# A change to a kernel

A Trainium2 kernel in raw Bass. Each change is traced through the code before it is run; then its result is given, and at the end why.

## The inputs

The reference program's inputs, by name, type and shape:

~~~text
L0_attn_hidden_states: float32 [8, 256, 256]
L0_attn_Wq: float32 [2048, 256]
L0_attn_Wk: float32 [2048, 256]
L0_attn_Wv: float32 [4096, 256]
L0_attn_Wo: float32 [256, 4096]
L0_attn_Wq_conv: float32 [2048, 128, 4]
L0_attn_bq_conv: float32 [2048]
L0_attn_Wk_conv: float32 [2048, 128, 4]
L0_attn_bk_conv: float32 [2048]
L0_attn_Wg: float32 [16, 256]
L0_attn_bg: float32 [16]
L0_attn_Wb: float32 [16, 256]
L0_attn_bb: float32 [16]
L0_ffn_gate_w: float32 [256, 7]
L0_ffn_expert_bias: float32 [7]
L0_ffn_shared_w1: float32 [1, 256, 256]
L0_ffn_shared_w2: float32 [1, 128, 256]
L0_ffn_routed_w1: float32 [7, 256, 256]
L0_ffn_routed_w2: float32 [7, 128, 256]
L1_attn_w_qkv: float32 [768, 256]
L1_attn_w_swiglu: float32 [2048, 256]
L1_attn_w_out: float32 [256, 1024]
L1_ffn_gate_w: float32 [8, 256]
L1_ffn_w1: float32 [8, 176, 256]
L1_ffn_w2: float32 [8, 176, 256]
L1_ffn_w3: float32 [8, 256, 176]
L1_ffn_sw1: float32 [352, 256]
L1_ffn_sw2: float32 [352, 256]
L1_ffn_sw3: float32 [256, 352]
L2_attn_wq: float32 [256, 256]
L2_attn_bq: float32 [256]
L2_attn_wk: float32 [256, 256]
L2_attn_bk: float32 [256]
L2_attn_wv: float32 [256, 256]
L2_attn_bv: float32 [256]
L2_attn_wo: float32 [256, 256]
L2_attn_bo: float32 [256]
L2_ffn_Wsh_up: float32 [2, 256, 128]
L2_ffn_Wsh_down: float32 [2, 128, 256]
L2_ffn_Wrt_up: float32 [16, 256, 128]
L2_ffn_Wrt_down: float32 [16, 128, 256]
L2_ffn_W_router: float32 [256, 16]
L3_attn_Wq: float32 [16, 256]
L3_attn_Wk: float32 [16, 256]
L3_attn_Wog: float32 [256, 256]
L3_attn_Wig: float32 [256, 256]
L3_attn_g_weight: float32 [256]
L3_ffn_W_router: float32 [8, 256]
L3_ffn_W_sgate: float32 [1, 256]
L3_ffn_Ws_gate_up: float32 [256, 1408]
L3_ffn_Ws_down: float32 [704, 256]
L3_ffn_We_gate_up: float32 [8, 256, 352]
L3_ffn_We_down: float32 [8, 176, 256]
~~~

## The kernel

This version passes the check below. Parts that the changes do not touch are left out, as marked.

~~~python
import concourse.bass as bass
from concourse import mybir
from contextlib import ExitStack
F32 = mybir.dt.float32
F32R = mybir.dt.float32r
BF16 = mybir.dt.bfloat16
I32 = mybir.dt.int32
F16 = mybir.dt.float16
ACT = mybir.ActivationFunctionType
ALU = mybir.AluOpType
AX = mybir.AxisListType
P = 128
B, S, D = 8, 256, 256
T = B * S
NT = T // P
KC = D // P
W = 512
# ... lines 18 to 29 left out
PIECES = 4
# ... lines 31 to 35 left out
PAIR_COL = HEAD_COLS
# ... lines 37 to 57 left out
        self.J, self.act, self.scale = J, act, scale
        self.cols = 2 * KC * P + D
class Sparse:
    def __init__(self, E, F, J, pre, act, gated, router):
        self.E, self.F, self.J, self.pre, self.act, self.gated, self.router = E, F, J, pre, act, gated, router
        self.ups = 2 if gated else 1
        self.cols = self.ups * KC * P + D
# ... lines 65 to 69 left out
        self.base = J * self.cols
        self.width = self.base + E * self.ecols
        self.pieces = J + E * self.per
        self.blocks = (2 * T + E * (P - 1)) // P
        self.steps = NW * J
        self.early = pre * J
        self.late = self.steps - self.early
        self.slots = self.paced()
    def added_in(self, w):
        return max(0, (w + 1) * self.J - self.early)
# ... lines 80 to 92 left out
class Stage:
    def __init__(self, kind, name, before, tailed):
        self.kind, self.name = kind, name
        self.f = FFNS[name] if kind == 'ffn' else None
        self.m = MOES[name] if kind == 'moe' else None
        self.tailed, self.next = tailed, None
        self.routed = kind == 'moe' or name == 'L0'
        self.router = self.m.router if self.m else 0
        (self.pieces, self.steps, self.ln, self.tr, self.l0, self.moe, self.rt, self.added, self.blocks, self.xd, self.gates) = before
# ... lines 102 to 110 left out
FFNW = max(_f.J * _f.cols for _f in FFNS.values())
EXPERTS = NW * L0_E
EARLY_UPS = 2 * len(SHIFTS) + NW
RAW_SLOTS, RAW_COLS = 4, 768
MOEW = max(_m.width for _m in MOES.values())
MAXB = max(_m.blocks for _m in MOES.values())
NBP = 48
# ... lines 118 to 123 stand in the diff
def build(nc, d, out):
    with ExitStack() as ctx:
        def size_of(shape, dt):
            n = 2 if dt in (BF16, F16) else 4
            for s in shape[1:]:
                n *= s
            return -(-n // 64) * 64
        class Region:
            def __init__(self, lo, hi):
                self.hi, self.at = hi, lo
            def put(self, name, shape, dt=F32):
                t = nc.alloc_sbuf_tensor_at(name, shape, dt, offset=self.at)
                self.at += size_of(shape, dt)
                assert self.at <= self.hi, (name, self.at - self.hi)
# ... lines 138 to 162 left out
        IOH = main.put('IOH', [P, P], F16)
        IDH = main.put('IDH', [P, NT], F16)
# ... lines 165 to 169 left out
        IDX = main.put('IDX', [P, NBP], I32)
        EBI = main.put('EBI', [1, NBP], I32)
# ... lines 172 to 207 left out
        SGS = r.put('SGS', [P, 2, W])
        SHH = r.put('SHH', [P, 2, W], F32R)
        SHL = r.put('SHL', [P, 2, W], F32R)
# ... lines 211 to 225 left out
        AHOT = r2.put('AHOT', [P, 2, CHUNK, NBP], F16)
        BHOT = r2.put('BHOT', [P, 2, CHUNK, P], F16)
        HOT = r2.put('HOT', [P, CHUNK, NBP], F16)
# ... lines 229 to 232 left out
        POS = r.put('POS', [P, 2 * NT])
        PBI = r.put('PBI', [P, 2 * NT], I32)
        LOH, BLH = (r.put(n, [P, 2 * NT], F16) for n in ('LOH', 'BLH'))
# ... lines 236 to 255 left out
        HWH = r.put('HWH', [P, 2, ALL_COLS], F32R)
        HWL = r.put('HWL', [P, 2, ALL_COLS], F32R)
# ... lines 258 to 342 left out
        dyo = nc.dram_tensor('dyo', [NBP * P, D], F32).ap()
        def sem(name):
            return ctx.enter_context(nc.semaphore(name))
# ... lines 346 to 352 left out
        ln_var, ln_sd, ln_rs = sem('ln_var'), sem('ln_sd'), sem('ln_rs')
        xn_ready, turned, xt_hi, xt_lo = sem('xn_ready'), sem('turned'), sem('xt_hi'), sem('xt_lo')
        logits, lg_sb = sem('logits'), sem('lg_sb')
        l0_made, l0_sigmoid, l0_turned, l0_copied, sg_done = (sem(n) for n in (
            'l0_made', 'l0_sigmoid', 'l0_turned', 'l0_copied', 'sg_done'))
# ... lines 358 to 363 stand in the diff
        y_in = [sem(f'y_in{i}') for i in range(YGS // 2)]
        b_turned, b_xhi, b_xlo, b_up, b_act, b_hid, b_hturned, b_hhi, b_hlo, b_down, b_kept = (sem(n) for n in (
            'b_turned', 'b_xhi', 'b_xlo', 'b_up', 'b_act', 'b_hid', 'b_hturned', 'b_hhi', 'b_hlo', 'b_down', 'b_kept'))
        flags, nflags = sem('flags'), sem('nflags')
        up_done, act_done, prod_done, h_done = sem('up_done'), sem('act_done'), sem('prod_done'), sem('h_done')
        hh_done, h_ready, down_done = sem('hh_done'), sem('h_ready'), sem('down_done')
# ... lines 370 to 397 left out
        pieces = steps = ln = tr = l0 = moe = rt = added = blocks = xd = gates = 0
        for s in STAGES:
            kind, _, name = s.partition(':')
            tailed = len(stages) and stages[-1].kind == 'moe' and kind in ('moe', 'attn1', 'attn2')
            st = Stage(kind, name, (pieces, steps, ln, tr, l0, moe, rt, added, blocks, xd, gates), tailed)
            if tailed:
                stages[-1].next = st
            if kind == 'ffn':
                pieces += st.f.J
                steps += NW * st.f.J
# ... lines 408 to 410 left out
            if kind == 'moe':
                pieces += st.m.pieces
                steps += st.m.steps
                gates += st.m.steps * st.m.gated
                moe += 1
# ... lines 416 to 441 left out
        step = Steps()
        def f32(ap):
            return ap.bitcast(F32)
# ... lines 445 to 460 left out
        def tables_vector(dve):
            dve.wait_ge(ld_c, 112)
            nc.vector.tensor_copy(TRB[:, :, :], MCR[:, 0:2 * P].rearrange('p (n m) -> p n m', n=2)).then_inc(consts, 1)
            nc.vector.tensor_copy(IOH[:, :], MCR[:, 2 * P:3 * P]).then_inc(consts, 1)
# ... lines 465 to 477 left out
            nc.vector.tensor_tensor(RWS[:, :, :, 16:32], RWR[:, :, :, :], f32(RWS[:, :, :, 0:16]), ALU.subtract).then_inc(consts, 1)
        def twice(a):
            return a[:, :].rearrange('p (m t) -> p m t', m=2)
        def front_moments(dve, st, g):
            tiles, part = tiles_of(g)
# ... lines 483 to 511 left out
        def front_norm(act, st, g):
            act.wait_ge(ln_rs, GROUPS * st.ln + g + 1)
            if st.tailed and g:
                act.wait_ge(turned, st.tr * HALF + 2 * g)
                if st.kind == 'moe':
                    act.wait_ge(xn_out, 16 * (GROUPS * st.moe + g))
# ... lines 518 to 593 left out
        def pair_low(dve, o, n, p):
            dve.wait_ge(xt_hi, n * HALF + p + 1)
            part = slice(p * 2 * P, (p + 1) * 2 * P)
            nc.vector.tensor_tensor(XTL[:, :, part], o[:, :].rearrange('p (k t) -> p k t', k=KC), f32(XTH[:, :, part]),
                                    ALU.subtract).then_inc(xt_lo, 1)
# ... lines 599 to 655 left out
        def route0_vector(dve, st):
            dve.wait_ge(r_logits, HALF * (st.rt + 1))
            nc.vector.tensor_tensor(LG[:, :, 0:8], bank[4][:, 0:NT * 16].rearrange('p (t e) -> p t e', e=16)[:, :, 0:8],
                                    EB[:, :].unsqueeze(1).to_broadcast([P, NT, 8]), ALU.add).then_inc(l0_made, 1)
# ... lines 660 to 665 left out
            for half in range(2):
                tiles = slice(8 * half, 8 * half + 8)
                nc.vector.tensor_copy(SCW[:, tiles, :].rearrange('p t (e r) -> p t e r', r=16),
                                      CB[:, tiles, 0:L0_E].unsqueeze(3).to_broadcast([P, 8, L0_E, 16])).then_inc(l0_made, 1)
        def search0_flags(dve, st, n):
# ... lines 671 to 676 left out
            nc.vector.tensor_scalar(FLG[:, :], CNT[:, :], float(L0_CAP), None, ALU.is_ge).then_inc(flags, 1)
        def search0_least(dve, st, n):
# ... lines 679 to 682 left out
            if n == len(SHIFTS) - 1:
                nc.vector.tensor_copy(LOW[:, :], LO[:, :].to_broadcast([112, P])).then_inc(l0_made, 1)
        def keep0_flags(dve, st):
# ... lines 686 to 690 left out
            nc.vector.tensor_tensor(EQ[:, 1, :, :], score, least, ALU.is_equal).then_inc(l0_made, 1)
# ... lines 692 to 710 left out
        def up_tensor(pe, st, j, a, tok):
            ff = st.f
            pe.wait_ge(w_ready, st.pieces + j + 1)
# ... lines 714 to 718 left out
        def down_tensor(st, j, a, first, final, low=6):
# ... lines 720 to 726 left out
        def round_tensor(pe, st, i):
            ff = st.f
            before = at(nc.tensor, i, ff.J, st.steps)
            for j in range(ff.J):
                up_tensor(pe, st, j, j % 2, at(nc.tensor, i, W, 0)).then_inc(up_done, 1)
                if j:
                    pe.wait_ge(h_ready, before + j)
# ... lines 734 to 736 left out
        def last_down(pe, st, count):
            pe.wait_ge(h_ready, count)
            down_tensor(st, st.f.J - 1, (st.f.J - 1) % 2, False, True)
        def round_scalar(act, st, i):
            ff = st.f
            before = at(nc.scalar, i, ff.J, st.steps)
            for j in range(ff.J):
# ... lines 744 to 748 left out
                nc.scalar.activation(HH[:, j % 2, :], HF[:, j % 2, :], ACT.Copy).then_inc(hh_done, 1)
        def round_vector(dve, st, i):
            ff = st.f
            before = at(nc.vector, i, ff.J, st.steps)
            for j in range(ff.J):
# ... lines 754 to 761 left out
                dve.wait_ge(hh_done, before + (j + 1))
                nc.vector.tensor_tensor(HL[:, LOW_SLOT[a], :], HF[:, a, :], f32(HH[:, a, :]), ALU.subtract).then_inc(h_ready, 1)
        def add_result(st, tile, low=6):
# ... lines 765 to 777 left out
        def aft_vector(dve, st):
            rounds(dve, round_vector, st)
            dve.wait_ge(down_done, st.steps + NW * st.f.J)
# ... lines 781 to 785 left out
        def l0_tensor(pe, st):
            front_tensor(pe, st)
            def up(s):
                w, j = (s, 0) if s < NW else expert_of(s - NW)
                if s >= 2:
                    pe.wait_ge(h_done, st.steps + s - 1)
                up_tensor(pe, st, j, s % 2, w * W).then_inc(up_done, 1)
            def shared_out(w):
                pe.wait_ge(h_ready, st.steps + w + 1)
# ... lines 795 to 797 left out
            def down(i):
# ... lines 799 to 805 left out
                pe.wait_ge(h_ready, st.steps + NW + i + 1)
# ... lines 807 to 828 left out
        def l0_scalar(act, st):
            front_scalar(act, st)
            route0_scalar(act, st)
            def silu(s):
                act.wait_ge(up_done, st.steps + s + 1)
                nc.scalar.activation(GS[:, s % 2, :], bank[s % 2][:, :], ACT.Silu).then_inc(act_done, 1)
            def shared_high(w):
                if w >= 2:
                    act.wait_ge(down_done, st.steps + w - 1)
                act.wait_ge(h_done, st.steps + w + 1)
                nc.scalar.activation(HH[:, w % 2, :], HF[:, w % 2, :], ACT.Copy).then_inc(hh_done, 1)
            def high(i):
                w, j = expert_of(i)
                act.wait_ge(down_done, st.steps + NW + max(i - 2, 0))
                act.wait_ge(h_done, st.steps + NW + i + 1)
                nc.scalar.activation(HH[:, i % 3, :], HID[:, j - 1, w * W:(w + 1) * W], ACT.Copy).then_inc(hh_done, 1)
# ... lines 845 to 867 left out
        def l0_pool(pool, st):
            for i in range(EXPERTS):
                w, j = expert_of(i)
                pool.wait_ge(h_ready, st.steps + NW + i)
                pool.wait_ge(down_done, st.steps + NW + max(i - 2, 0))
                pool.wait_ge(hh_done, st.steps + NW + i + 1)
                nc.gpsimd.tensor_tensor(HL[:, LOW_SLOT[i % 3], :], HID[:, j - 1, w * W:(w + 1) * W], f32(HH[:, i % 3, :]),
                                        ALU.subtract).then_inc(h_ready, 1)
        def l0_vector(dve, st):
            front_vector(dve, st)
            route0_vector(dve, st)
            def product(s):
                w, j = (s, 0) if s < NW else expert_of(s - NW)
                o = HID[:, j - 1, w * W:(w + 1) * W] if j else HF[:, s % 2, :]
                dve.wait_ge(act_done, st.steps + s + 1)
                nc.vector.tensor_tensor(o, GS[:, s % 2, :], bank[2 + s % 2][:, :], ALU.mult).then_inc(h_done, 1)
            def shared_low(w):
                if w >= 2:
                    dve.wait_ge(down_done, st.steps + w - 1)
                dve.wait_ge(hh_done, st.steps + w + 1)
                nc.vector.tensor_tensor(HL[:, LOW_SLOT[w % 2], :], HF[:, w % 2, :], f32(HH[:, w % 2, :]), ALU.subtract).then_inc(h_ready, 1)
            def shared_in(w):
                dve.wait_ge(down_done, st.steps + w + 1)
                add_result(st, w * (W // P)).then_inc(shared_done, 1)
            def added(i):
                w, j = expert_of(i)
                dve.wait_ge(down_done, st.steps + NW + i + 1)
# ... lines 895 to 937 left out
        def moe_logits(pe, st, p):
# ... lines 939 to 942 left out
            for k in range(KC):
                x = slice(p * 2 * P, (p + 1) * 2 * P)
# ... lines 945 to 959 left out
        def shared_up(pe, st, s):
            m = st.m
            w, j = divmod(s, m.J)
            if w == 0:
                pe.wait_ge(w_ready, st.pieces + j + 1)
            for u in range(m.ups):
                for k in range(KC):
                    col = j * m.cols + (u * KC + k) * P
# ... lines 968 to 970 left out
        def shared_down(pe, st, s):
            m = st.m
            w, j = divmod(s, m.J)
            col = j * m.cols + m.cols - D
            pe.wait_ge(h_ready, st.steps + s + 1)
            if j == 0 and st.added + w:
                pe.wait_ge(shared_added, st.added + w)
            for u in range(W // P):
                hid = slice(u * P, (u + 1) * P)
                last = mm3(bank[6 + u // 2][:, (u % 2) * D:(u % 2 + 1) * D],
                           (SHH[:, s % 2, hid], SHL[:, s % 2, hid]), (MWH[:, col:col + D], MWL[:, col:col + D]),
                           j == 0 and u % 2 == 0, j == m.J - 1 and u % 2 == 1)
            last.then_inc(down_done, 1)
        def moe_prefix(pe, st):
            n = st.m.E * NT
            counted = MB[:, 0:st.m.E, :].rearrange('p e t -> p (e t)')
            pe.wait_ge(routed, 4 * st.moe + 2)
            nc.tensor.matmul(bank[COUNT][:, 0:n], TRB[:, 0, :], counted, start=True, stop=True)
            nc.tensor.matmul(bank[COUNT][:, 256:256 + n], TRB[:, 1, :], counted, start=True, stop=True).then_inc(r_prefix, 1)
# ... lines 990 to 995 stand in the diff
            last.then_inc(r_hot_read, 1)
        def moe_tensor(pe, st):
            m = st.m
            F2 = m.ups * m.F
            if not st.tailed:
                front_tensor(pe, st)
            for s in range(m.early):
# ... lines 1003 to 1013 left out
            if m.early == 6:
                moe_inverse(pe, st, 2)
            shared_down(pe, st, m.early - 1)
            if m.early == 6:
# ... lines 1018 to 1028 left out
            def up(b, col):
# ... lines 1030 to 1033 left out
                for k in range(KC):
                    part = bass.ds(col + k * (m.piece if m.gated else P), F2)
                    x = slice(k * P, (k + 1) * P)
# ... lines 1037 to 1058 left out
            pe.wait_ge(routed, 4 * st.moe + 3)
            pe.wait_ge(w_ready, st.pieces + m.pieces)
            cols = []
# ... lines 1062 to 1096 left out
        def shared_scalar(act, st, s):
            a = s % 2
            act.wait_ge(up_done, st.steps + s + 1)
            nc.scalar.activation(SGS[:, a, :], bank[a][:, :], st.m.act).then_inc(act_done, 1)
            if st.m.gated:
                act.wait_ge(h_done, st.gates + s + 1)
            else:
                act.wait_ge(act_done, st.steps + s + 1)
            nc.scalar.activation(SHH[:, a, :], SGS[:, a, :], ACT.Copy).then_inc(hh_done, 1)
        def piece_of(m, j):
            return (j * m.cols, m.cols) if j < m.J else (m.base + (j - m.J) * m.piece, m.piece)
        def pieces_by(m, s):
            return m.pieces if s == m.early else max(min(m.J, 4), -(-m.pieces * s // m.early))
        def pieces_high(act, st, lo, hi):
            for j in range(lo, hi):
                n = st.pieces + j
                at_, cols = piece_of(st.m, j)
                act.wait_ge(raw_in[n % RAW_SLOTS], 16 * (n // RAW_SLOTS + 1))
                nc.scalar.activation(MWH[:, at_:at_ + cols], RAW[:, n % RAW_SLOTS, 0:cols], ACT.Copy).then_inc(w_hi, 1)
        def moe_scalar(act, st):
# ... lines 1117 to 1121 left out
            act.wait_ge(routed, 4 * st.moe + 1)
            if m.E + 1 == 9 and st.name == 'L3':
                nc.scalar.activation(SGT[:, :].unsqueeze(2), bank[LOGIT][:, 0:256].rearrange('p (t e) -> p t e', e=16)[:, :, 8:9], ACT.Sigmoid).then_inc(sg_done, 1)
                act.wait_ge(sg_done, st.moe - 3)
                nc.scalar.activation(SGT[:, :], SGT[:, :], ACT.Copy, scale=0.5)
            nc.scalar.activation(ME[:, :, 0:m.E], ML1[:, :, 0:m.E], ACT.Exp).then_inc(r_exp, 1)
            act.wait_ge(xn_out, 16 * GROUPS * (st.moe + 1))
# ... lines 1129 to 1158 left out
            for k in range(m.front_of(GROUPS - 1) + (4 if nx else 1)):
                if k < m.late:
                    shared_scalar(act, st, m.early + k)
                for g in range(GROUPS if nx else 0):
# ... lines 1163 to 1169 left out
                    if k == done + 1:
                        front_norm(act, nx, g)
                        if nx.kind == 'moe':
# ... lines 1173 to 1175 left out
        def moe_best(st, which):
# ... lines 1177 to 1181 left out
            order = ORD[:, 0:E].unsqueeze(1).to_broadcast([P, NT, E])
            step(nc.vector.tensor_reduce(most, src, AX.X, ALU.max))
            step(nc.vector.tensor_tensor(hot, src, most.unsqueeze(2).to_broadcast([P, NT, E]), ALU.is_ge))
            step(nc.vector.tensor_tensor(hot, hot, order, ALU.mult))
            step(nc.vector.tensor_reduce(first, hot, AX.X, ALU.max))
            step(nc.vector.tensor_tensor(hot, hot, first.unsqueeze(2).to_broadcast([P, NT, E]), ALU.is_equal))
        def moe_shift(dve, st):
# ... lines 1189 to 1192 left out
            nc.vector.tensor_tensor(ML1[:, :, 0:E], lg, MS[:, 0, :].unsqueeze(2).to_broadcast([P, NT, E]), ALU.subtract).then_inc(routed, 1)
        def moe_first(dve, st):
            E = st.m.E
            me = ME[:, :, 0:E]
            dve.wait_ge(r_exp, st.moe + 1)
            step(nc.vector.tensor_reduce(MS[:, 1, :], me, AX.X, ALU.add))
            step(nc.vector.reciprocal(MS[:, 1, :], MS[:, 1, :]))
            step(nc.vector.scalar_tensor_tensor(me, me, 0.5, MS[:, 1, :].unsqueeze(2).to_broadcast([P, NT, E]), ALU.mult, ALU.mult))
# ... lines 1201 to 1206 left out
        def moe_places(dve, st):
# ... lines 1208 to 1210 left out
            dve.wait_ge(r_prefix, st.moe + 1)
            step(nc.vector.tensor_tensor_scan(flat(SCN), flat(RST), bank[COUNT][:, 256:256 + E * NT], 0.0, ALU.mult, ALU.add))
            some = PRD[:, 0, 0:E, :]
            step(nc.vector.tensor_tensor(some, SCN[:, 0:E, NT - 1:NT].to_broadcast([P, E, NT]),
                                         M128[:, :].unsqueeze(1).to_broadcast([P, E, NT]), ALU.is_gt))
            step(nc.vector.tensor_reduce(NBL[:, 0:E], some, AX.X, ALU.add))
            step(nc.vector.tensor_tensor_scan(CBE[:, 0:E], ONE16[:, 0:E], NBL[:, 0:E], 0.0, ALU.mult, ALU.add))
            step(nc.vector.tensor_tensor(EBE[:, 0:E], CBE[:, 0:E], NBL[:, 0:E], ALU.subtract))
            step(nc.vector.tensor_tensor(SCN[:, 0:E, :], SCN[:, 0:E, :], totals, ALU.subtract))
            step(nc.vector.tensor_tensor(SCN[:, 0:E, :], SCN[:, 0:E, :], before, ALU.add))
            step(nc.vector.scalar_tensor_tensor(SCN[:, 0:E, :], EBE[:, 0:E].unsqueeze(2).to_broadcast([P, E, NT]), float(P),
                                                SCN[:, 0:E, :], ALU.mult, ALU.add))
        def moe_slots(dve, st):
            E = st.m.E
            step(nc.vector.tensor_tensor(PRD[:, :, :, 0:E], MM[:, :, :, 0:E],
                                         SCN[:, 0:E, :].rearrange('p e t -> p t e').unsqueeze(1).to_broadcast([P, 2, NT, E]), ALU.mult))
            step(nc.vector.tensor_reduce(POS[:, :].rearrange('p (c t) -> p c t', c=2), PRD[:, :, :, 0:E], AX.X, ALU.add))
# ... lines 1228 to 1234 stand in the diff
            tiles = slice(c * CHUNK % NT, c * CHUNK % NT + CHUNK)
            if c >= 2:
# ... lines 1237 to 1246 stand in the diff
            step(nc.vector.tensor_tensor(ebc, IOH[0:1, 0:NBP].unsqueeze(2).to_broadcast([1, NBP, m.E]),
                                         CBE[0:1, 0:m.E].unsqueeze(1).to_broadcast([1, NBP, m.E]), ALU.is_ge))
            step(nc.vector.tensor_reduce(EBF[:, :], ebc, AX.X, ALU.add))
            ecols, base = (SIZES[0:1, 2 * m.router + i:2 * m.router + i + 1].to_broadcast([1, NBP]) for i in range(2))
            step(nc.vector.scalar_tensor_tensor(EBF[:, :], EBF[:, :], float(m.E - 1), ecols, ALU.min, ALU.mult))
            nc.vector.tensor_tensor(EBI[:, :], EBF[:, :], base, ALU.add).then_inc(routed, 1)
# ... lines 1253 to 1270 stand in the diff
                o = bank[6 + q][:, :].rearrange('p (t d) -> p t d', t=2)
                tile = w * (W // P) + 2 * q
                if st.name == 'L3':
                    for t in range(2):
                        x = X[:, tile + t, :]
# ... lines 1276 to 1280 left out
        def combine(dve, st, t, c):
            n = NT * st.moe + t
# ... lines 1283 to 1291 left out
                nc.vector.scalar_tensor_tensor(x, weighted, W12[:, 1, t:t + 1], x, ALU.mult, ALU.add).then_inc(x_done, 1)
        def moe_vector(dve, st):
            m = st.m
            if not st.tailed:
                front_vector(dve, st)
# ... lines 1297 to 1303 stand in the diff
                    moe_second(dve, st)
                if s == 1:
                    moe_places(dve, st)
                if s == 2:
                    moe_slots(dve, st)
# ... lines 1309 to 1316 left out
                if s == (5 if m.early == 6 else 7):
                    moe_index(dve, st)
            shared_add(dve, st, m.pre - 1)
            def low(b):
                n = st.blocks + b
                dve.wait_ge(b_xhi, n + 1)
                nc.vector.tensor_tensor(GL[:, b % DEEP, :], bank[X_BANK[b % 2]][:, 0:D], f32(GH[:, b % DEEP, :]),
                                        ALU.subtract).then_inc(b_xlo, 1)
# ... lines 1325 to 1327 left out
            def hidden_low(b):
                dve.wait_ge(b_hhi, st.blocks + b + 1)
                nc.vector.tensor_tensor(HTL[0:m.hid, b % DEEP, 0:m.HC, :],
                                        bank[TURNED_BANK[b % 2]][0:m.hid, 0:m.HC * P].rearrange('p (c t) -> p c t', t=P),
                                        f32(HTH[0:m.hid, b % DEEP, 0:m.HC, :]), ALU.subtract).then_inc(b_hlo, 1)
# ... lines 1333 to 1348 left out
            for k in range(m.front_of(GROUPS - 1) + (3 if nx else 1)):
                tiles = [t for t in range(NT) if k == m.slot_of(t)]
                if k < m.late:
                    shared_product(dve, st, m.early + k)
                for g in range(GROUPS if nx else 0):
                    done = m.front_of(g)
                    if k == done + 1:
                        front_deviations(dve, nx, g)
                    if k == done + 2:
                        front_low(dve, nx, 2 * g)
                        front_low(dve, nx, 2 * g + 1)
# ... lines 1360 to 1366 stand in the diff
                for t in tiles:
                    combine(dve, st, t, 1)
# ... lines 1369 to 1385 stand in the diff
                n = st.blocks + b
                if n >= XGS:
                    pool.wait_ge(b_turned, n - XGS + 1)
                nc.gpsimd.indirect_dma_start(MXG[:, n % XGS, :], None, dxn, bass.IndirectOffsetOnAxis(ap=IDX[:, b:b + 1], axis=0)
                                             ).then_inc(x_in[n % XGS], 16)
            last = st.blocks + m.blocks
            for i in range(3):
                pool.wait_ge(y_out[i], 16 * ((last - i + 2) // 3))
            for t in range(NT):
                if t >= YGS // 2:
                    pool.wait_ge(x_done, st.xd + t - YGS // 2 + 1)
                for c in range(2):
                    i = 2 * (NT * st.moe + t) + c
                    nc.gpsimd.indirect_dma_start(YG[:, i % YGS, :], None, dyo[0:m.blocks * P, :],
                                                 bass.IndirectOffsetOnAxis(ap=POSI[:, c * NT + t:c * NT + t + 1], axis=0)
                                                 ).then_inc(y_in[i // 2 % (YGS // 2)], 16)
        def moe_sync(sp, st):
            m = st.m
            for j in range(m.pieces):
                n = st.pieces + j
                if n >= RAW_SLOTS:
                    sp.wait_ge(w_ready, n - RAW_SLOTS + 1)
                if j < m.J:
                    sp.dma_start(RAW[:, n % RAW_SLOTS, 0:m.cols], d['s' + st.name][j, :, :]).then_inc(raw_in[n % RAW_SLOTS], 16)
# ... lines 1410 to 1423 left out
        def attn0_tensor(pe, st):
# ... lines 1425 to 1436 left out
            def result(s, done):
                a = s % 2
                pe.wait_ge(p_ready, done + (s + 1))
                for b in range(2):
                    o = bank[6 + b]
                    v = lambda t: (VH[:, a, 2 * b + t, :], VL[:, a, 2 * b + t, :])
                    p = lambda lo: (PH[:, b, lo:lo + P], PL[:, b, lo:lo + P])
# ... lines 1444 to 1447 left out
            def pair(i):
# ... lines 1449 to 1451 left out
                pieces = at(nc.tensor, i, 2 * PIECES, st.pieces)
                def weights(hh, col, n=P):
                    return HWH[:, hh, col:col + n], HWL[:, hh, col:col + n]
                for s in range(STEPS):
                    hh, n = divmod(s, NW)
                    if n == 0:
                        pe.wait_ge(w_ready, pieces + PIECES * (hh + 1))
# ... lines 1459 to 1513 left out
        def attn0_scalar(act, st):
# ... lines 1515 to 1522 left out
            def pair(i):
# ... lines 1524 to 1526 left out
                for s in range(STEPS):
# ... lines 1528 to 1541 left out
                    for q in PIECES_AT[n]:
                        act.wait_ge(raw_in[q], at(nc.scalar, i, 32, 16 * (st.pieces // PIECES + hh + 2)))
# ... lines 1544 to 1568 left out
        def attn0_prepare(dve, st):
            for hi in (QPH, QPL):
                nc.vector.memset(hi[:, :, 0:CK - 1].bitcast(F32), 0.0).then_inc(prepared, 1)
            for hi in (KEH, KEL):
                nc.vector.memset(hi[:, :, :, 0:1].bitcast(F32), 0.0).then_inc(prepared, 1)
# ... lines 1574 to 1576 left out
            nc.vector.tensor_tensor(WBGL[:, :, :], WBG[:, :, :], f32(WBGH[:, :, :]), ALU.subtract).then_inc(prepared, 1)
        def attn0_vector(dve, st):
# ... lines 1579 to 1598 left out
            def scores_lo(s, done):
                dve.wait_ge(p_hi, done + (s + 1))
                nc.vector.tensor_tensor(PL[:, :, :], PF[:, :, :], f32(PH[:, :, :]), ALU.subtract).then_inc(p_ready, 1)
# ... lines 1602 to 1608 left out
            def pair(i):
# ... lines 1610 to 1612 left out
                for s in range(STEPS):
                    hh, n = divmod(s, NW)
                    if n == 0:
                        dve.wait_ge(m_hi, heads + (hh + 1))
                        nc.vector.tensor_tensor(ML[:, :, :], bank[4][:, :].rearrange('p (k d) -> p k d', k=KC),
                                                f32(MH[:, :, :]), ALU.subtract).then_inc(m_ready, 1)
                    dve.wait_ge(pre_hi, done * 3 + (3 * s + 1))
                    nc.vector.tensor_tensor(QPL[:, :, CK - 1:CK - 1 + S], bank[0][:, :].rearrange('p (b t) -> p b t', b=2),
                                            f32(QPH[:, :, CK - 1:CK - 1 + S]), ALU.subtract).then_inc(pre_ready, 1)
# ... lines 1622 to 1625 left out
                    nc.vector.tensor_tensor(DF[:, 1, :, :], pre[:, 1], evens(), ALU.subtract).then_inc(d_done, 1)
                    dve.wait_ge(pre_hi, done * 3 + (3 * s + 3))
                    nc.vector.tensor_tensor(KEL[:, EVEN, :, 1:1 + H2], pre[:, 0], f32(KEH[:, EVEN, :, 1:1 + H2]),
                                            ALU.subtract).then_inc(pre_ready, 1)
# ... lines 1630 to 1649 left out
        def attn0_pool(pool, st):
            def tap_sums(parity, pairs):
                taps = RAW[:, 1, 0:CK * P].rearrange('p (j two c) -> p j two c', two=2, c=P)
                both = RAW[:, 1:RAW_SLOTS:2, PIECE:PIECE + P]
                hi, lo = (a[:, parity, PAIR_COL:PAIR_COL + 2 * P].rearrange('p (j c) -> p j c', c=P) for a in (HWH, HWL))
                nc.gpsimd.tensor_tensor(both, taps[:, :, 0, :], taps[:, :, 1, :], ALU.add).then_inc(pair_split, 1)
                nc.gpsimd.tensor_tensor(hi, taps[:, :, 0, :], taps[:, :, 1, :], ALU.add).then_inc(pair_split, 1)
                pool.wait_ge(pair_split, pairs + 2)
                nc.gpsimd.tensor_tensor(lo, both, f32(hi), ALU.subtract)
            def piece_lo(parity, slot, split):
                part = slice(slot * PIECE, (slot + 1) * PIECE)
                pool.wait_ge(w_hi, split)
                nc.gpsimd.tensor_tensor(HWL[:, parity, part], RAW[:, slot, 0:PIECE], f32(HWH[:, parity, part]),
                                        ALU.subtract).then_inc(w_ready, 1)
# ... lines 1664 to 1672 left out
            with pool.Fori(0, PAIRS) as i:
                done = nc.gpsimd.snap(i * STEPS)
                for s in range(STEPS):
                    hh, n = divmod(s, NW)
                    pool.wait_ge(d_hi, done + (s + 1))
                    nc.gpsimd.tensor_tensor(KEL[:, 0:2, :, 1:1 + H2], DF[:, :, :, :], f32(KEH[:, 0:2, :, 1:1 + H2]),
                                            ALU.subtract).then_inc(d_lo, 1)
# ... lines 1680 to 1686 left out
                    if n == 0:
                        nxt = nc.gpsimd.snap(i * 2 + (hh + 1))
                        nc.gpsimd.tensor_copy(HBIAS[:, 1 - hh, :].unsqueeze(1), CBIAS[:, bass.ds(nxt, 1), :]).then_inc(bias_in, 1)
                    for q, (src, hi, lo) in enumerate(((QG, QH, QL), (KS, KH, KL))):
                        pool.wait_ge(qk_hi, done * 2 + (2 * s + q + 1))
                        nc.gpsimd.tensor_tensor(lo[:, :], src[:, :], f32(hi[:, :]), ALU.subtract).then_inc(qk_ready, 1)
        def attn0_sync(sp, st):
# ... lines 1694 to 1696 left out
            for q in range(PIECES):
                sp.wait_ge(w_ready, st.pieces + q - RAW_SLOTS + 1)
# ... lines 1699 to 1703 left out
            def spread_rows(n, rows, gates):
                cols = slice(n * W, (n + 1) * W)
                sp.dma_start(BB[:, cols], dgates[rows, cols].to_broadcast([P, W])).then_inc(rows_in[n], 16)
                sp.dma_start(GB[:, cols], dgates[gates, cols].to_broadcast([P, W])).then_inc(rows_in[n], 16)
            for n in range(NW):
                spread_rows(n, slice(0, 1), slice(HK, HK + 1))
            with sp.Fori(0, PAIRS) as i:
                for hh in range(2):
                    for q in range(PIECES):
                        sp.wait_ge(w_ready, i * (2 * PIECES) + (st.pieces + PIECES * (hh + 1) + q - RAW_SLOTS + 1))
# ... lines 1714 to 1740 left out
        def attn1_tensor(pe, st):
            pe.wait_ge(w_ready, st.pieces + KC)
# ... lines 1743 to 1859 left out
        def attn1_pool(pool, st):
# ... lines 1861 to 1864 left out
            for t in range(NT):
# ... lines 1866 to 1868 left out
                nc.gpsimd.tensor_tensor(WFL[:, t % 4, :], WF[:, t % 4, :], f32(WFH[:, t % 4, :]), ALU.subtract).then_inc(aft_pool, 1)
# ... lines 1870 to 1906 left out
        def attn2_tensor(pe, st):
# ... lines 1908 to 1991 left out
            pe.wait_ge(w_ready, st.pieces + 4)
# ... lines 1993 to 2043 left out
        def attn2_vector(dve, st):
            def low(half):
                dve.wait_ge(qk_high, 2 * (half + 1))
                for m in range(2):
                    c = half % KC
                    nc.vector.scalar_tensor_tensor(QKL[:, m, c, :], bank[1][:, m * S:(m + 1) * S], ABIAS[:, m, c:c + 1],
                                                   f32(QKH[:, m, c, :]), ALU.add, ALU.subtract).then_inc(qk_low, 1)
            def keep_values(b):
# ... lines 2052 to 2054 left out
                nc.vector.tensor_tensor(VF[:, :, :], bank[1][:, :].rearrange('p (t d) -> p t d', t=2),
                                        BVO[:, 0, :].unsqueeze(1).to_broadcast([P, 2, D]), ALU.add).then_inc(v_sum, 1)
# ... lines 2057 to 2066 left out
            def over_least(n):
                dve.wait_ge(s_masked, n + 1)
                part = SX[:, n % RING2, 0:P]
                nc.vector.tensor_scalar(part, part, MN[:, n % RING2, 0:1], None, ALU.subtract).then_inc(s_less0, 1)
# ... lines 2071 to 2077 left out
            def over(b):
# ... lines 2079 to 2081 left out
                nc.vector.tensor_tensor(YO[:, :, :], bank[1][:, :].rearrange('p (t d) -> p t d', t=2),
                                        BVO[:, 1, :].unsqueeze(1).to_broadcast([P, 2, D]), ALU.add).then_inc(o_bias, 1)
# ... lines 2084 to 2107 left out
        def attn2_sync(sp, st):
            for t, name in ((ABIAS, 'abias'), (FMASK, 'fmask'), (REPR, 'rep')):
                sp.dma_start(t[tuple([slice(None)] * len(t.shape))], d[name]).then_inc(ld_c, 16)
            for n in range(2):
                sp.dma_start(BVO[:, n, :], d['bvo'][n:n + 1, :].to_broadcast([P, D])).then_inc(ld_c, 16)
        SCORE_BANKS = (4, 5, 6, 7, 0, 1)
        def attn2_pool(pool, st):
# ... lines 2115 to 2126 left out
            def over_least(n):
                pool.wait_ge(s_masked, n + 1)
                part = SX[:, n % RING2, P:TRI]
                nc.gpsimd.tensor_scalar(part, part, MN[:, n % RING2, 1:2], None, ALU.subtract).then_inc(s_less1, 1)
            def result_low(half):
                c = half % KC
                pool.wait_ge(o_hi, half + 1)
                nc.gpsimd.tensor_tensor(OTL[:, c, :], ON[:, c, :], f32(OTH[:, c, :]), ALU.subtract).then_inc(o_lo, 1)
# ... lines 2135 to 2152 left out
        def attn3_tensor(pe, st):
            pe.wait_ge(xt_lo, (st.tr + 1) * HALF)
            for m in range(2):
                for k in range(KC):
                    for b in range(B):
                        n = (m * KC + k) * B + b
                        w = slice(n % 4 * P, (n % 4 + 1) * P)
                        if n % 4 == 0:
                            pe.wait_ge(w_ready, st.pieces + n // 4 + 1)
# ... lines 2162 to 2164 left out
            pe.wait_ge(w_ready, st.pieces + 10)
# ... lines 2166 to 2238 left out
        def attn3_vector(dve, st):
            dve.wait_ge(w_ready, st.pieces + POOL_PIECES)
            for n in range(POOL_PIECES, 10):
                dve.wait_ge(gw_hi, n - POOL_PIECES + 1)
                nc.vector.tensor_tensor(GWL[:, n, :], RAW[:, (st.pieces + n) % RAW_SLOTS, 0:512], f32(GWH[:, n, :]),
                                        ALU.subtract).then_inc(w_ready, 1)
# ... lines 2245 to 2266 left out
            for r, o in enumerate(SCORE_BANKS):
                dve.wait_ge(gs_done, r + 1)
                nc.vector.tensor_tensor(ATA[:, 2 * r:2 * r + 2, :, :], bank[o][:, :].rearrange('p (n b t) -> p n b t', n=2, b=B),
                                        TMASK[:, 2 * r * GC:2 * (r + 1) * GC].rearrange('p (n t) -> p n t', n=2).unsqueeze(2)
                                        .to_broadcast([P, 2, B, GC]), ALU.mult).then_inc(gs_masked, 1)
            dve.wait_ge(gs_masked, len(SCORE_BANKS))
            with dve.Fori(0, B // 2) as i:
# ... lines 2274 to 2277 left out
                for a in range(2):
                    dve.wait_ge(go_hi, two + (a + 1))
                    nc.vector.tensor_tensor(GTL[:, a, :, :], bank[2 + a][:, :].rearrange('p (c t) -> p c t', c=KC), f32(GTH[:, a, :, :]),
                                            ALU.subtract).then_inc(go_lo, 1)
# ... lines 2282 to 2300 left out
        def attn3_sync(sp, st):
            sp.dma_start(GMASK[:, :], d['gmask']).then_inc(ld_c, 16)
            sp.dma_start(TMASK[:, :], d['tmask']).then_inc(ld_c, 16)
            sp.dma_start(GG[:, :], d['gg'].to_broadcast([P, D])).then_inc(ld_c, 16)
        block = ctx.enter_context(nc.Block())
        def load_pieces(sp, st, src, count, cols):
            for j in range(count):
# ... lines 2308 to 2310 left out
                sp.dma_start(RAW[:, n % RAW_SLOTS, 0:cols], src[j, :, :]).then_inc(raw_in[n % RAW_SLOTS], 16)
        @block.sync
        def _(sp):
# ... lines 2314 to 2319 left out
            sp.dma_start(EB[:, :], d['ebias'].to_broadcast([P, 8])).then_inc(ld_c, 16)
            sp.dma_start(ORD[:, :], d['order'].to_broadcast([P, 16])).then_inc(ld_c, 16)
# ... lines 2322 to 2348 left out
        def split_pieces(pool, st, count, cols, hi, lo):
            for j in range(count):
# ... lines 2351 to 2353 left out
                nc.gpsimd.tensor_copy(hi(j), slot).then_inc(w_hi, 1)
                pool.wait_ge(w_hi, n + 1)
                nc.gpsimd.tensor_tensor(lo(j), slot, f32(hi(j)), ALU.subtract).then_inc(w_ready, 1)
        @block.gpsimd
        def _(pool):
            for st in stages:
# ... lines 2360 to 2373 left out
                if st.kind == 'ffn':
                    cols = st.f.cols
# ... lines 2376 to 2439 left out
def kernel(**a):
# ... lines 2441 to 2443 left out
    def chunks(w):
# ... lines 2445 to 2535 left out
~~~

## The check

Each version is built for the chip and then run in the instruction-level simulator with its race detector on. The run must end, and the outputs must be finite and agree with the reference within bounds. A version can fail by a data race, a semaphore race, a deadlock, NaN or inf, wrong values, a read of memory that it has not written, or a refusal by the build. The simulator fills memory that was never written with NaN and refuses most reads of bytes that still belong to an earlier tile. The race detector takes semaphore waits and drains, with what follows from them, as order. Queue order serves between TensorE's matmuls and transposes, except in the row-tile case below; on another engine it does not order a compute instruction's write after an earlier compute instruction's read, whatever the distance. It also counts as data races, when nothing orders them, two engines on one PSUM bank and 32-partition quadrant, reads included; two matmuls from different row tiles of one tiling mode into one bank and quadrant; and two Pool instructions in which different Q7 cores both read or both write the same 16 partitions, the cores being counted from each operand's start partition. A wait on an engine's compute instruction covers its earlier compute instructions. Most reads of SBUF or PSUM bytes last written under another tensor's name are refused, padding included.

## Change 1, to the kernel above

~~~diff
--- before.py
+++ after.py
@@ -118,6 +118,7 @@
 CHUNK = 8
 XGS, YGS = 4, 8
 LAGS, DEEP = 2, 3
+LOWS_BY_VECTOR = 2
 GROUP = W // P
 GROUPS = NT // GROUP
 STAGES = ['ffn:L0','attn0','ffn:L0','moe:L1','attn1','ffn:AFT','moe:L1','moe:L2','attn2','moe:L2','moe:L3','attn3','moe:L3']
@@ -358,6 +359,7 @@
         shared_done = sem('shared_done')
         r_logits, routed, r_exp, r_prefix, r_hot, r_hot_read = (sem(n) for n in (
             'r_logits', 'routed', 'r_exp', 'r_prefix', 'r_hot', 'r_hot_read'))
+        slots_made, r_columns = sem('slots_made'), sem('r_columns')
         xn_out, shared_added, half_added = sem('xn_out'), sem('shared_added'), sem('half_added')
         x_in = [sem(f'x_in{i}') for i in range(XGS)]
         y_out = [sem(f'y_out{i}') for i in range(3)]
@@ -990,6 +992,7 @@
         def moe_inverse(pe, st, c):
             chunks = 2 * NT // CHUNK
             pe.wait_ge(r_hot, chunks * st.moe + c + 1)
+            pe.wait_ge(r_columns, chunks * st.moe + c + 1)
             for i in range(CHUNK):
                 last = nc.tensor.matmul(bank[LOGIT][:, INDEX_COL:INDEX_COL + NBP], BHOT[:, c % 2, i, :], AHOT[:, c % 2, i, :],
                                         start=c == 0 and i == 0, stop=c == chunks - 1 and i == CHUNK - 1)
@@ -1228,7 +1231,8 @@
             step(nc.vector.tensor_copy(POSI[:, :], POS[:, :]))
             step(nc.vector.tensor_tensor(PBI[:, :], POSI[:, :], SEVEN[:, :], ALU.logical_shift_right))
             nc.vector.tensor_tensor(BLH[:, :], PBI[:, :], ONE16[:, 0:1].to_broadcast([P, 2 * NT]), ALU.mult)
-            step(nc.vector.scalar_tensor_tensor(LOH[:, :], PBI[:, :], -float(P), POS[:, :], ALU.mult, ALU.add))
+            nc.vector.scalar_tensor_tensor(LOH[:, :], PBI[:, :], -float(P), POS[:, :], ALU.mult, ALU.add).then_inc(slots_made, 1)
+            dve.wait_ge(slots_made, st.moe + 1)
         def moe_hot(dve, st, c):
             chunks = 2 * NT // CHUNK
             cols = slice(c * CHUNK, (c + 1) * CHUNK)
@@ -1237,10 +1241,18 @@
                 dve.wait_ge(r_hot_read, chunks * st.moe + c - 1)
             step(nc.vector.tensor_tensor(HOT[:, :, :], BLH[:, cols].unsqueeze(2).to_broadcast([P, CHUNK, NBP]),
                                          IOH[:, 0:NBP].unsqueeze(1).to_broadcast([P, CHUNK, NBP]), ALU.is_equal))
-            step(nc.vector.tensor_tensor(AHOT[:, c % 2, :, :], HOT[:, :, :],
-                                         IDH[:, tiles].unsqueeze(2).to_broadcast([P, CHUNK, NBP]), ALU.mult))
-            nc.vector.tensor_tensor(BHOT[:, c % 2, :, :], LOH[:, cols].unsqueeze(2).to_broadcast([P, CHUNK, P]),
-                                    IOH[:, :].unsqueeze(1).to_broadcast([P, CHUNK, P]), ALU.is_equal).then_inc(r_hot, 1)
+            nc.vector.tensor_tensor(AHOT[:, c % 2, :, :], HOT[:, :, :],
+                                    IDH[:, tiles].unsqueeze(2).to_broadcast([P, CHUNK, NBP]), ALU.mult).then_inc(r_hot, 1)
+            if st.tailed:
+                hot_columns(dve, st, c)
+        def hot_columns(queue, st, c):
+            engine = nc.vector if st.tailed else nc.gpsimd
+            cols = slice(c * CHUNK, (c + 1) * CHUNK)
+            queue.wait_ge(slots_made, st.moe + 1)
+            if c >= 2:
+                queue.wait_ge(r_hot_read, 2 * NT // CHUNK * st.moe + c - 1)
+            engine.tensor_tensor(BHOT[:, c % 2, :, :], LOH[:, cols].unsqueeze(2).to_broadcast([P, CHUNK, P]),
+                                 IOH[:, :].unsqueeze(1).to_broadcast([P, CHUNK, P]), ALU.is_equal).then_inc(r_columns, 1)
         def moe_experts(dve, st):
             m = st.m
             ebc = EBC[:, :, 0:m.E]
@@ -1253,18 +1265,15 @@
         def moe_index(dve, st):
             dve.wait_ge(r_hot_read, 2 * NT // CHUNK * (st.moe + 1))
             nc.vector.tensor_copy(IDX[:, :], bank[LOGIT][:, INDEX_COL:INDEX_COL + NBP]).then_inc(routed, 1)
-        def shared_vector(dve, st, s):
-            shared_product(dve, st, s)
-            shared_low(dve, st, s)
         def shared_product(dve, st, s):
             a = s % 2
             dve.wait_ge(act_done, st.steps + s + 1)
             if st.m.gated:
                 nc.vector.tensor_tensor(SGS[:, a, :], SGS[:, a, :], bank[2 + a][:, :], ALU.mult).then_inc(h_done, 1)
-        def shared_low(dve, st, s):
+        def shared_low(queue, engine, st, s):
             a = s % 2
-            dve.wait_ge(hh_done, st.steps + s + 1)
-            nc.vector.tensor_tensor(SHL[:, a, :], SGS[:, a, :], f32(SHH[:, a, :]), ALU.subtract).then_inc(h_ready, 1)
+            queue.wait_ge(hh_done, st.steps + s + 1)
+            engine.tensor_tensor(SHL[:, a, :], SGS[:, a, :], f32(SHH[:, a, :]), ALU.subtract).then_inc(h_ready, 1)
         def shared_add(dve, st, w):
             dve.wait_ge(down_done, st.steps + st.m.J * (w + 1))
             for q in range(2):
@@ -1297,7 +1306,9 @@
             moe_shift(dve, st)
             moe_first(dve, st)
             for s in range(m.early):
-                shared_vector(dve, st, s)
+                shared_product(dve, st, s)
+                if s < LOWS_BY_VECTOR:
+                    shared_low(dve, nc.vector, st, s)
                 if s % m.J == 0 and s:
                     shared_add(dve, st, s // m.J - 1)
                 if s == 0:
@@ -1360,7 +1371,7 @@
                 for t in tiles:
                     combine(dve, st, t, 0)
                 if k < m.late:
-                    shared_low(dve, st, m.early + k)
+                    shared_low(dve, nc.vector, st, m.early + k)
                 for w in range(m.pre, NW):
                     if k == m.added_in(w):
                         shared_add(dve, st, w)
@@ -1369,17 +1380,26 @@
                 for g in range(GROUPS if nx else 0):
                     if k == m.front_of(g):
                         front_moments(dve, nx, g)
-        def moe_pool(pool, st):
-            m = st.m
-            for j in range(m.pieces):
+        def pieces_low(pool, st, lo, hi):
+            for j in range(lo, hi):
                 n = st.pieces + j
-                at_, cols = piece_of(m, j)
+                at_, cols = piece_of(st.m, j)
                 if not st.tailed:
                     pool.wait_ge(raw_in[n % RAW_SLOTS], 16 * (n // RAW_SLOTS + 1))
                     nc.gpsimd.tensor_copy(MWH[:, at_:at_ + cols], RAW[:, n % RAW_SLOTS, 0:cols]).then_inc(w_hi, 1)
                 pool.wait_ge(w_hi, n + 1)
                 nc.gpsimd.tensor_tensor(MWL[:, at_:at_ + cols], RAW[:, n % RAW_SLOTS, 0:cols], f32(MWH[:, at_:at_ + cols]),
                                         ALU.subtract).then_inc(w_ready, 1)
+        def moe_pool(pool, st):
+            m = st.m
+            pieces_low(pool, st, 0, m.pieces if not st.tailed else min(m.J, 4))
+            for s in range(m.early):
+                if s >= LOWS_BY_VECTOR:
+                    shared_low(pool, nc.gpsimd, st, s)
+                if not st.tailed and 2 <= s < 2 + 2 * NT // CHUNK:
+                    hot_columns(pool, st, s - 2)
+                if st.tailed:
+                    pieces_low(pool, st, pieces_by(m, s), pieces_by(m, s + 1))
             pool.wait_ge(xn_out, 16 * GROUPS * (st.moe + 1))
             pool.wait_ge(routed, 4 * st.moe + 4)
             for b in range(m.blocks):
~~~

### Trace

1. The hunks in order.
 - A constant `LOWS_BY_VECTOR = 2`.
 - Two new semaphores, `slots_made` and `r_columns`.
 - `moe_inverse` gains a wait on `r_columns`.
 - `moe_slots`: the write of `LOH` increments `slots_made` in place of `step`, and the vector waits for it.
 - `moe_hot`: the `AHOT` product loses its `step` and now carries the `r_hot` increment. `BHOT` moves to `hot_columns`, on vector if tailed and on Pool otherwise.
 - `shared_vector` is removed, and `shared_low` takes a queue and an engine.
 - The early loop of `moe_vector` makes lows 0 and 1 only. The late loop keeps its lows on vector.
 - `moe_pool` is split into `pieces_low` plus a loop over `m.early` that makes lows from 2 up, hot columns 0 to 3 when not tailed, and the interleaved pieces when tailed.

2. `slots_made`. One increment per moe stage and a wait for `st.moe + 1`. The stages carry moe = 0, 1, 2 and so on, so the values are 1, 2, 3. The increment sits on the last instruction of `moe_slots`. The unstepped `BLH` write goes before it on the same engine, and a wait on an engine's compute instruction covers its earlier compute instructions. Both `BLH` and `LOH` are complete for the vector and for Pool. `IOH` was written by vector at the start and is covered by the same wait. This closes.

3. `r_columns`. `chunks = 2 * NT // CHUNK = 32 // 8 = 4`. One increment per chunk gives 4 per stage, all from one engine within a stage. The wait values are 4·moe + 1 to 4·moe + 4. Between a Pool stage and a vector stage, `moe_index` on vector waits for `r_hot_read` 4·(moe+1), which follows `moe_inverse(3)` and therefore all four column writes. No mixed increments meet one wait.

4. `BHOT` reuse. For c = 2, slot 0, the writer waits for `r_hot_read >= 4·moe + 1`, which is inverse(0). For c = 3, slot 1, the wait is for inverse(1). For c = 0 and 1, `slots_made` follows the vector's earlier `moe_index`, which waited for all inverses of the previous moe stage. All operands are SBUF, so Pool may touch them. `LOH` read by Pool is rewritten in a later stage only after `moe_index` has seen inverse(3), which waited for `r_columns`. This closes.

5. `AHOT` reuse. The vector's own `r_hot_read` wait for c >= 2 is kept. `r_hot` now fires from the `AHOT` write, and `moe_inverse` waits for it plus `r_columns`. Both matmul operands are ready. This closes.

6. `HOT`, the single buffer `[P, CHUNK, NBP]` with no `c % 2`. The old sequence was: write HOT, `step`; read HOT into AHOT, `step`; write BHOT. The second `step` made the vector wait until the read of HOT had finished. In the new sequence the reader is `nc.vector.tensor_tensor(AHOT[:, c % 2, :, :], HOT[:, :, :], ...).then_inc(r_hot, 1)` and nothing on the vector waits for `r_hot`. Does anything order the next `moe_hot` write of HOT after that read?
 - c = 0 then c = 1: `moe_hot(1)` has no `r_hot_read` wait, since c < 2. It goes straight to `nc.vector.tensor_tensor(HOT[:, :, :], ...)`.
 - c = 1 then c = 2: the wait is `r_hot_read >= 4·moe + 1`, which is inverse(0). It covers the read made for chunk 0, not the one for chunk 1.
 - c = 2 then c = 3: the wait is for inverse(1), covering chunk 1's read and not chunk 2's.
 - The `step` inside `moe_hot(c+1)` comes after the new HOT write, so it cannot help.
 - If tailed, `hot_columns` stands between, with a wait on `slots_made`, already met before chunk 0, and on an `r_hot_read` value that is equally old.

7. Waits from the surrounding loop. The next trip calls `shared_product`, which waits for `act_done`. That increment follows `up_done` from `shared_up`, and ScalarE waits for `h_done` of a product issued before the hot chunk. For this to cover AHOT(c), PE would have to pass inverse(c) before that `shared_up`. With `m.early == 6`, `moe_inverse(2)` stands after the whole loop of ups, so no `act_done` of the early loop can cover chunk 2's read. `shared_low` is no longer on vector there. `moe_experts` contains steps that would cover one gap if placed in it, but the calls of `moe_hot` and `moe_experts` are in left-out lines. A single call would cover one gap of three. No printed line closes the others.

8. Is queue order enough? The detector does not order a write after an earlier read on a vector queue, whatever the distance. The Trainium skill's page on VectorE describes the DRAIN as a start-to-start gap and not a visibility fence. The read of HOT and the next write of HOT are thus an unordered pair on the same bytes.

9. `h_ready` with two producers. Lows 0 and 1 come from vector, low 2 and on from Pool. If gated, Pool's low(2) waits for `hh_done` of step 2, which follows `h_done` of product(2), issued on vector after low(1). Low(1) is covered. If not gated, `hh_done` of step 2 needs only `up_done` and `act_done`. With PE running one step ahead (`shared_down(pe, st, m.early - 1)` stands after the loop), `shared_up` of step 2 would need only low(0). Pool's low(2) could then lift `h_ready` to the value `shared_down(1)` waits for before the vector's low(1). That is a possible semaphore race. Which moes are ungated is in left-out lines, so it stays conditional.

10. `SHL` and `SGS` under Pool. Low(s) waits for `hh_done`, after up(s), after down(s-2) on PE, so slot `s % 2` of `SHL` is free. `SGS` is rewritten after up(s), after down(s-2) waited for low(s-2). The first late low on vector follows PE's `shared_down(m.early - 1)`, which waited for Pool's last low. These close.

11. Deadlock. Not tailed: Pool finishes all pieces first, as before, then goes low(2), cols(0), low(3), cols(1), low(4), cols(2), low(5), cols(3). cols(2) needs inverse(0), whose own columns came two trips earlier. With early = 6, `moe_inverse(2)` needs cols(2), before low(5), and `shared_down(5)` needs low(5), before cols(3). No cycle shows. Tailed: `pieces_by(m, 0)` is `min(J, 4)`, so the ranges join without gap or overlap. The order of highs on ScalarE is left out, and no cycle shows in print.

12. Weighing. The `HOT` write after an unwaited read arises in the first moe stage, on every schedule, and no printed wait closes it. The `h_ready` mix depends on an ungated moe and would come slightly earlier in such a stage. Values would probably be right, since the vector works in order. The forecast is a data race on `HOT`, between the AHOT product of one chunk and the comparison of the next.

Verdict before the run: it fails with a data race (chance of passing: 9 in 100).

### Result

The version was refused by the build.

~~~text
AssertionError: tensor_tensor on nc.gpsimd: is_equal with in0 dt.float16, in1 dt.float16 and out dt.float16 has no Pool-engine datapath: with a floating-point out the Pool engine runs only pow, or add, subtract and mult on floating-point inputs (neuron-cc: NCC_IBIR766 "the Pool engine only supports pow/add/subtract/mult for float TensorTensor", or NCC_IXCG966 / NCC_IXCG083 when in0 is a 32- or 64-bit integer); use nc.vector.tensor_tensor
  line 2377, in build: @block.gpsimd
  line 2383, in _: moe_pool(pool, st)
  line 1400, in moe_pool: hot_columns(pool, st, s - 2)
  line 1254, in hot_columns: engine.tensor_tensor(BHOT[:, c % 2, :, :], LOH[:, cols].unsqueeze(2).to_broadcast([P, CHUNK, P]),
~~~

## Trying a fix

The message refuses an `is_equal` on `nc.gpsimd` with `in0`, `in1` and `out` all float16: for float output the Pool engine runs only pow, add, subtract and mult. `hot_columns` picks `nc.gpsimd` when not tailed, and `LOH`, `IOH` and `BHOT` are F16. The changed line is `engine = nc.vector if st.tailed else nc.gpsimd`. The comparison needs the vector in every stage; the Pool lows use `subtract` and can stay. Two faults stand behind it. Step 6's `HOT` rewrite needs a wait for the previous `AHOT` product, which `r_hot` counts. Step 9's `h_ready` has two producers, so Pool's low(s) must wait for low(s-1), as `l0_pool` does; an ungated moe likely needs this.

~~~diff
--- before.py
+++ after.py
@@ -1240,12 +1240,13 @@
             if c >= 2:
                 dve.wait_ge(r_hot_read, chunks * st.moe + c - 1)
+            if c:
+                dve.wait_ge(r_hot, chunks * st.moe + c)
             step(nc.vector.tensor_tensor(HOT[:, :, :], BLH[:, cols].unsqueeze(2).to_broadcast([P, CHUNK, NBP]),
                                          IOH[:, 0:NBP].unsqueeze(1).to_broadcast([P, CHUNK, NBP]), ALU.is_equal))
             nc.vector.tensor_tensor(AHOT[:, c % 2, :, :], HOT[:, :, :],
                                     IDH[:, tiles].unsqueeze(2).to_broadcast([P, CHUNK, NBP]), ALU.mult).then_inc(r_hot, 1)
-            if st.tailed:
-                hot_columns(dve, st, c)
+            hot_columns(dve, st, c)
         def hot_columns(queue, st, c):
-            engine = nc.vector if st.tailed else nc.gpsimd
+            engine = nc.vector
             cols = slice(c * CHUNK, (c + 1) * CHUNK)
             queue.wait_ge(slots_made, st.moe + 1)
@@ -1396,7 +1397,6 @@
             for s in range(m.early):
                 if s >= LOWS_BY_VECTOR:
+                    pool.wait_ge(h_ready, st.steps + s)
                     shared_low(pool, nc.gpsimd, st, s)
-                if not st.tailed and 2 <= s < 2 + 2 * NT // CHUNK:
-                    hot_columns(pool, st, s - 2)
                 if st.tailed:
                     pieces_low(pool, st, pieces_by(m, s), pieces_by(m, s + 1))
~~~

No float comparison remains on Pool. The `r_hot` wait puts each `HOT` rewrite after the read of the chunk before, and the `h_ready` wait puts every Pool low after the low before it, so no count mixes. Both waits are met by earlier work, so they add no cycle of their own. The remaining risk lies in left-out lines: the order of highs and lows in tailed stages, and orders that the vector's former `hh_done` waits supplied. Chance of passing: 72 in 100.

The patched version passed the check.

The pass confirms that no float `tensor_tensor` comparison of the refused kind is left on Pool; the patched version was not run on a chip. The patch cures the refusal but gives up Pool's `BHOT` work in stages that are not tailed. The lows from 2 up stay on Pool. The added waits on `r_hot` and `h_ready` were not tested alone. That an ungated moe needs the latter is a guess at left-out lines; a wait at `s == LOWS_BY_VECTOR` alone would order the first Pool low.

## Why change 1 failed

The rule comes from the builder's message: a Pool `tensor_tensor` with a floating-point output has only pow, add, subtract and mult. Before the change `moe_hot` issued the `BHOT` comparison on `nc.vector`, and the printed `nc.gpsimd.tensor_tensor` calls were adds and subtracts, which fit that rule. The moved `shared_low` subtracts as well.

On a chip. The build refuses this version, so no program exists and nothing reaches a chip.

The trace in hindsight. Step 4 went wrong. It wrote "All operands are SBUF, so Pool may touch them", which settles the memory but not whether Pool has the operation `ALU.is_equal` on F16. The allocations of `IOH`, `BHOT` and `LOH` print the dtype, and `hot_columns` prints the operation. Every printed Pool `tensor_tensor` of the passing kernel is an add or a subtract, a sign that the comparison needed its own check.

Steps 6 to 8 found a gap on `HOT` that no printed wait closes, but the build stops first, so the forecast of a data race named the wrong kind of failure. The first kernel closed it with `step` around the `AHOT` product; the patched version closes it with a wait on `r_hot`. No run shows the race.

Step 9 suspected an `h_ready` mix. The patched version adds a wait before each Pool low, which agrees with the suspicion but does not prove it; no run shows such a race. Step 10 closed the change to late lows through `shared_down(m.early - 1)`. The link to the vector's queue, which it left unsaid, is printed: after the early loop `shared_add(dve, st, m.pre - 1)` waits for `down_done` at `st.steps + st.m.J * m.pre`, which is `st.steps + m.early`, the increment of that `shared_down`. The patched version adds no wait there and passes.

To carry over. When an instruction moves from VectorE to Pool, check its operation together with its dtypes as well as its memory. By the builder's message, a Pool `tensor_tensor` with a floating-point output allows only pow, or add, subtract and mult on floating-point inputs.
